# A change to a kernel

A Trainium2 kernel in raw Bass. Each change is traced through the code before it is run; then its result is given, and at the end why.

## The inputs

From the reference program:

~~~python
kernel_name = 'mk_cond_resid_d2_seqx_r8_217b00'
~~~

The reference program's inputs, by name, type and shape:

~~~text
x: float32 [32, 32, 512]
itok_Bx16_0_63: int32 [32, 16]
itok_B_207_1644: int32 [32]
itok_B_0_15: int32 [32]
L0_cond_Wq: float32 [4096, 512]
L0_cond_Wk: float32 [1024, 512]
L0_cond_Wv: float32 [1024, 512]
L0_cond_Wo: float32 [512, 4096]
L0_cond_q_norm_w: float32 [128]
L0_cond_k_norm_w: float32 [128]
L0_cond_k_cache: float32 [64, 32, 8, 128]
L0_cond_v_cache: float32 [64, 32, 8, 128]
L1_cond_weights: float32 [16, 32, 32]
~~~

## The kernel

This version passes the check below. Parts that the changes do not touch are left out, as marked.

~~~python
from contextlib import ExitStack
import numpy as np
import concourse.bass as bass
from concourse import mybir
F32 = mybir.dt.float32
F32R = mybir.dt.float32r
I32 = mybir.dt.int32
ALU = mybir.AluOpType
ACT = mybir.ActivationFunctionType
AX = mybir.AxisListType
P = 128
B, S, HID = 32, 32, 512
D, HQ, HK = 128, 32, 8
R = HQ // HK
PAGES, PSIZE, NPP = 64, 32, 16
CACHED = NPP * PSIZE
KEYS = CACHED + S
HALF = KEYS // 2
NPG = NPP + 1
TOK = B * S
TILES = TOK // P
BT = P // S
KC = HID // P
NC_ = 512
CHUNKS = 2 * HK * D // NC_ + HQ * D // NC_
EPS = 1e-6
# ... lines 27 to 32 stand in the diff
PI2_A = 6.28125
PI2_B = float(np.float32(np.floor((2 * np.pi - PI2_A) * 2.0 ** 20) / 2.0 ** 20))
PI2_C = float(np.float32(2 * np.pi - PI2_A - PI2_B))
class Unit:
    def __init__(self, base, j):
        self.base, self.j = base, j
    def back(self, n):
        return Unit(self.base, self.j - n)
    def n(self, plus=0):
        return self.base + (self.j + plus)
    def static(self):
        return isinstance(self.base, int)
    def within(self, end):
        return not self.static() or 0 <= self.n() < end
    def slot(self, k):
        return self.j % k
def wait(eng, sem, value):
    if not isinstance(value, int) or value > 0:
        eng.wait_ge(sem, value)
def waits(eng, passed, pairs):
    for sem, v in pairs:
        wait(eng, sem, v)
    eng.sem_inc(passed, 1)
class Scope:
    def __init__(self, nc):
        self.nc, self.ctx = nc, ExitStack()
    def sb(self, name, shape, dt=F32):
        return self.ctx.enter_context(self.nc.sbuf_tensor(name, shape, dt))
    def ps(self, name, shape, dt=F32):
# ... lines 62 to 96 stand in the diff
        q_rs = sb("q_rs", [P, TILES, HQ])
# ... lines 98 to 106 stand in the diff
        sq_done = sem("sq_done")
        ss_done, ms_done, rs_done = sem("ss_done"), sem("ms_done"), sem("rs_done")
        m2_done, add_done, rp_done = sem("m2_done"), sem("add_done"), sem("rp_done")
        t_done, t_evac = sem("t_done"), sem("t_evac")
        out_sent = [sem(f"out_sent{i}") for i in range(4)]
        const_set, table_step, scale_moved = sem("const_set"), sem("table_step"), sem("scale_moved")
        KU = 2 * TILES
# ... lines 114 to 120 left out
        def run(eng, step, lag):
# ... lines 122 to 125 left out
            with eng.Fori(2, pairs - 1) as pair:
                for j in range(TRIP):
                    step(Unit(pair * TRIP, j))
            for j in range(TRIP + lag):
                step(Unit((pairs - 1) * TRIP, j))
# ... lines 131 to 152 stand in the diff
                    return
                o = v.slot(4)
                wait(sp, t_evac, v.n(1))
                tile = v.j % TILES
                if kind(v) == "v":
                    chunk = v.n() // TILES
                    dst = v_f[tile * P:(tile + 1) * P, chunk * NC_:(chunk + 1) * NC_]
                    src = outb[:, o, :]
                else:
                    col = (v.base // TILES + (v.j // TILES - 2)) * P
                    dst = kq_f[tile * BT:(tile + 1) * BT, :, bass.ds(col, P)].rearrange("b d c -> d b c")
                    src = outb[:, o, :].rearrange("p (b c) -> p b c", b=BT)
                sp.dma_start(dst, src).then_inc(out_sent[o], 16)
            run(sp, step, 2)
            for o in range(4):
# ... lines 168 to 190 stand in the diff
                        tr = nc.tensor.transpose(TP[v.slot(4)][:, h * P:(h + 1) * P], rp[:, v.slot(4), h * D:(h + 1) * D], ident[:, :])
                    tr.then_inc(t_done, 1)
# ... lines 193 to 202 stand in the diff
                    if kind(u) == "v":
                        o = u.slot(4)
                        wait(act, out_sent[o], u.n(-o) * 4)
                        nc.scalar.copy(outb[:, o, :], bank[:, :]).then_inc(qp_read, 1)
                    else:
                        wait(act, ss_done, turned(u) - 1)
                        nc.scalar.activation(sq[:, u.slot(2), :], bank[:, :], ACT.Square).then_inc(sq_done, 1)
# ... lines 210 to 213 left out
                if v.within(NU):
# ... lines 215 to 217 left out
                    else:
# ... lines 219 to 222 left out
                        src = TP[v.slot(4)][:, :].rearrange("p (r b s) -> p r b s", b=BT, r=4)
# ... lines 224 to 226 left out
        def _(pool):
            nc.gpsimd.memset(minus_half[:, :], -0.5).then_inc(const_set, 1)
            pool.wait_ge(const_set, 1)
            def step(u):
                if kind(u) == "v":
                    return
                n, p2, qk = turned(u), u.slot(2), int(kind(u) == "k")
                tile = u.j % TILES
                wait(pool, qp_read, u.n(1))
                wait(pool, rp_done, n - 1)
                r, o = heads4(raw[:, p2, :]), heads4(m2[:, p2, :])
                for half in range(2):
                    a, c = half * 64, (1 - half) * 64
                    tt = nc.gpsimd.tensor_tensor(o[:, :, a:a + 64], r[:, :, c:c + 64],
                                                 rope_s[:, qk, tile:tile + 1, a:a + 64].to_broadcast([P, 4, 64]), ALU.mult)
                tt.then_inc(m2_done, 1)
                wait(pool, ms_done, n + 1)
                if qk:
                    rs = k_rs[:, p2, :]
# ... lines 246 to 252 stand in the diff
            link = [0]
            def then(ins):
                link[0] += 1
                ins.then_inc(table_step, 1)
                dve.wait_ge(table_step, link[0])
            def split_w_piece(slot, k, part, chunk):
# ... lines 259 to 271 stand in the diff
                then(nc.vector.tensor_scalar(turn[:, :, :], ang[:, :, :], 1 / (2 * np.pi), off, ALU.mult, ALU.add))
                then(nc.vector.tensor_scalar(turn[:, :, :], turn[:, :, :], MAGIC, MAGIC, ALU.add, ALU.subtract))
                then(nc.vector.scalar_tensor_tensor(t[:, :, :], turn[:, :, :], -PI2_A, ang[:, :, :], ALU.mult, ALU.add))
                then(nc.vector.scalar_tensor_tensor(t[:, :, :], turn[:, :, :], -PI2_B, t[:, :, :], ALU.mult, ALU.add))
                then(nc.vector.scalar_tensor_tensor(t[:, :, :], turn[:, :, :], -PI2_C, t[:, :, :], ALU.mult, ALU.add))
                if off:
# ... lines 278 to 302 stand in the diff
                    wait(dve, qp_read, u.n(1))
                    wait(dve, rp_done, n - 1)
                    nc.vector.tensor_tensor(heads4(m1[:, p2, :]), heads4(raw[:, p2, :]),
                                            rope_c[:, qk, tile:tile + 1, :].to_broadcast([P, 4, D]), ALU.mult).then_inc(m1_done, 1)
                nxt = Unit(u.base // TILES, u.j // TILES + 1)
                if not nxt.static() or nxt.n() < CHUNKS:
                    slot = (u.j // TILES + 1) % 2
                    if tile == 0:
                        wait(dve, w_in[slot], (nxt.base // 2 + (nxt.j // 2 + 1)) * 16)
                        wait(dve, mm_done, u.n())
                    split_w_piece(slot, tile // 2, tile % 2, nxt)
                if kind(u) == "v":
                    return
                wait(dve, sq_done, n + 1)
                wait(dve, rs_done, n - 1)
                nc.vector.reduce_sum(ss[:, p2, :], heads4(sq[:, p2, :]), AX.X).then_inc(ss_done, 1)
                wait(dve, ss_done, n + 1)
                nc.vector.tensor_scalar(ms[:, p2, :], ss[:, p2, :], 1.0 / D, EPS, ALU.mult, ALU.add).then_inc(ms_done, 1)
# ... lines 321 to 323 left out
                if qk:
                    nc.vector.tensor_tensor(m1[:, p2, :], m1[:, p2, :], m2[:, p2, :], ALU.add).then_inc(add_done, 1)
                    wait(dve, add_done, n + 1)
                    wait(dve, rs_done, n + 1)
                    nc.vector.tensor_tensor(heads4(rp[:, u.slot(4), :]), heads4(m1[:, p2, :]),
                                            k_rs[:, p2, :].unsqueeze(2).to_broadcast([P, 4, D]), ALU.mult).then_inc(rp_done, 1)
                else:
# ... lines 331 to 367 stand in the diff
        pn = sb("pn", [P, 2, KEYS])
        top_s = sb("top_s", [P, NS])
        nbias = sb("nbias", [P, NS])
        total = sb("total", [P, NS])
        rtotal = sb("rtotal", [P, NS])
        pT = sb("pT", [P, 2, 5 * P])
        o_out = sb("o_out", [P, 2, HK * P])
# ... lines 375 to 385 stand in the diff
        s_done, mask_done, max_done, bias_done = sem("s_done"), sem("mask_done"), sem("max_done"), sem("bias_done")
        exp_done, rec_done, pn_done = sem("exp_done"), sem("rec_done"), sem("pn_done")
        pt_done, pt_evac, pv_done, o_evac = sem("pt_done"), sem("pt_evac"), sem("pv_done"), sem("o_evac")
        o_sent = [sem("o_sent0"), sem("o_sent1")]
# ... lines 390 to 397 left out
        def batch(u):
            return (u.base // HK) + u.j // HK
        def trips(u, plus=1):
            return (u.base // TRIP) + (u.j // TRIP + plus)
# ... lines 402 to 441 stand in the diff
                if u.within(UNITS):
                    p2, p4 = u.slot(2), u.slot(NS)
# ... lines 444 to 447 left out
                    for half in range(2):
# ... lines 449 to 452 left out
                        mm = nc.tensor.matmul(out, q_lo[:, p4, :], k_hi[:, p4, ks], start=False, stop=True)
# ... lines 454 to 476 left out
        def _(act):
            def step(u):
                v = u.back(3)
                if v.within(UNITS):
                    wait(act, pt_done, v.n(1))
                    wait(act, pv_done, v.n(-1))
                    nc.scalar.copy(pT[:, v.slot(2), 0:4 * P], TPa[:, 0:4 * P])
                    nc.scalar.copy(pT[0:S, v.slot(2), 4 * P:5 * P], TPa[0:S, 4 * P:5 * P]).then_inc(pt_evac, 1)
                if u.within(UNITS):
                    wait(act, bias_done, u.n(1))
                    wait(act, pn_done, u.n(-3))
                    nc.scalar.activation(prob[:, u.slot(NS), :], score[:, u.slot(2), :], ACT.Exp,
                                         bias=nbias[:, u.slot(NS):u.slot(NS) + 1], scale=q_scale[:, bass.ds(u.n(), 1)],
                                         accum_out=total[:, u.slot(NS):u.slot(NS) + 1]).then_inc(exp_done, 1)
                w = u.back(4)
                if w.within(UNITS):
                    par, h = (w.j // HK) % 2, w.j % HK
                    if h == 0:
                        wait(act, o_sent[par], trips(w, 0) * 16)
                    wait(act, pv_done, w.n(1))
                    nc.scalar.copy(o_out[:, par, h * P:(h + 1) * P], OP[:, w.slot(2), 0:P]).then_inc(o_evac, 1)
# ... lines 498 to 513 stand in the diff
                    h, par = x.j % HK, (x.j // HK + 1) % 2
# ... lines 515 to 524 stand in the diff
                    waits(pool, pool_passed, landed + [(s_done, u.n(-3)), (klo_done, u.n(-3))])
                    nc.gpsimd.tensor_scalar(k_hi[:, p4, :].rearrange("p (n c) -> p n c", c=PSIZE),
                                            k_raw[:, par, :, h * PSIZE:(h + 1) * PSIZE], 1.0, 1.0, ALU.mult, ALU.mult).then_inc(khi_done, 1)
                v = u.back(4)
                if v.within(UNITS):
                    waits(pool, pool_passed, [(rec_done, v.n(1)), (pt_done, v.n(-1))])
                    nc.gpsimd.tensor_scalar(pn[:, v.slot(2), :], prob[:, v.slot(NS), :], rtotal[:, v.slot(NS):v.slot(NS) + 1], 1.0,
                                            ALU.mult, ALU.mult).then_inc(pn_done, 1)
# ... lines 533 to 545 stand in the diff
                    par, h, p4 = (u.j // HK) % 2, u.j % HK, u.slot(NS)
                    if h == 0:
                        wait(dve, q_in[par], trips(u) * 16)
                    wait(dve, s_done, u.n(-3))
                    nc.vector.tensor_copy(q_hi[:, p4, :], q_raw[:, par, h * P:(h + 1) * P]).then_inc(qhi_done, 1)
                    wait(dve, khi_done, u.n(1))
                    nc.vector.tensor_tensor(k_lo[:, p4, :].rearrange("p (n c) -> p n c", c=PSIZE),
                                            k_raw[:, par, :, h * PSIZE:(h + 1) * PSIZE],
                                            k_hi[:, p4, :].bitcast(F32).rearrange("p (n c) -> p n c", c=PSIZE), ALU.subtract).then_inc(klo_done, 1)
                    wait(dve, qhi_done, u.n(1))
                    nc.vector.tensor_tensor(q_lo[:, p4, :], q_raw[:, par, h * P:(h + 1) * P], q_hi[:, p4, :].bitcast(F32), ALU.subtract).then_inc(qlo_done, 1)
                v = u.back(2)
                if v.within(UNITS):
# ... lines 559 to 565 stand in the diff
                    nc.vector.tensor_tensor_reduce(score[:, v.slot(2), :].rearrange("p (a c) -> p a c", a=2), SP_[v.slot(2)][:, :, 0:HALF],
# ... lines 567 to 573 stand in the diff
                    wait(dve, exp_done, w.n(1))
# ... lines 575 to 586 stand in the diff
        w_lo = sb("wo_lo", [P, 2, HID], F32R)
        x_sb = sb("x_sb", [P, TILES, HID])
        y_sb = sb("y_sb", [P, TILES, HID])
# ... lines 590 to 600 stand in the diff
            with eng.Fori(1, HK // 2) as trip:
                for j in range(2 * R):
# ... lines 603 to 605 left out
        def _(sp):
            def load(par, g, before):
# ... lines 608 to 616 stand in the diff
            for b in range(B):
                c = sp.value_load(cond_sb[0:1, b:b + 1], min_val=0, max_val=15)
                q = (b % BT) * S
                sp.dma_start(blocks[q:q + S, b // BT, q:q + S], mix[bass.ds(c, 1)].rearrange("o c d -> c (o d)")).then_inc(mix_in, 16)
# ... lines 621 to 627 left out
            sp.wait_ge(stored, 16 * TILES)
        @block.gpsimd
        def _(pool):
            nc.gpsimd.memset(blocks[:, :, :], 0.0).then_inc(zeroed, 1)
        @block.vector
        def _(dve):
# ... lines 634 to 643 stand in the diff
                wait(dve, whi_done, u.n(1))
                nc.vector.tensor_tensor(w_lo[:, p2, :], w_raw[:, par, r, :], w_hi[:, p2, :].bitcast(F32), ALU.subtract)
                wait(dve, ohi_done, u.n(1))
                nc.vector.tensor_tensor(o_lo[:, p2, :].rearrange("p (b s) -> p b s", s=S), src,
# ... lines 648 to 659 stand in the diff
                p2 = u.slot(2)
                first = u.static() and u.n() == 0
                wait(pe, parts_done, u.n(1))
                for t in range(TILES):
# ... lines 664 to 674 stand in the diff
                nc.tensor.matmul(Y[t][:, :], blocks[:, t, :], x_sb[:, t, :], start=True, stop=True).then_inc(mix_done, 1)
def program(nc, xT, x_tok, w_all, woT, seq, seq_tile, pages, page_of_chunk, cond, q_w, k_w, kT, v_c, mix, inv_freq, sidx, iota, eye, out):
# ... lines 677 to 690 stand in the diff
    a = {k: np.asarray(v) for k, v in inputs.items()}
    cont = np.ascontiguousarray
    x = a["x"].reshape(TOK, HID)
    w_all = np.concatenate([a["L0_cond_Wv"], a["L0_cond_Wk"], a["L0_cond_Wq"]], axis=0)
# ... lines 695 to 701 left out
        "seq_tile": cont(a["itok_B_207_1644"].reshape(TILES, BT).T.reshape(-1)),
# ... lines 703 to 721 left out
~~~

## The check

Each version is built for the chip and then run in the instruction-level simulator with its race detector on. The run must end, and the outputs must be finite and agree with the reference within bounds. A version can fail by a data race, a semaphore race, a deadlock, NaN or inf, wrong values, a read of memory that it has not written, or a refusal by the build. The simulator fills memory that was never written with NaN and refuses most reads of bytes that still belong to an earlier tile.

## Change 1, to the kernel above

~~~diff
--- before.py
+++ after.py
@@ -27,6 +27,7 @@
 SCALE = 1.0 / float(np.sqrt(D))
 MASKED = -1e30
 UNITS = B * HK
+ATTN_IN = 16 * (3 + BT)
 VCH = CACHED // P
 TRIP = 16
 MAGIC = 1.5 * 2.0 ** 23
@@ -62,35 +63,76 @@
         return self.ctx.enter_context(self.nc.psum_tensor(name, shape, dt))
     def sem(self, name):
         return self.ctx.enter_context(self.nc.semaphore(name))
+class Shared(Scope):
+    def __init__(self, nc):
+        super().__init__(nc)
+        sb, sem = self.sb, self.sem
+        self.ident = sb("ident", [P, P])
+        self.q_scale = sb("q_scale", [P, UNITS])
+        self.q_nscale = sb("q_nscale", [P, UNITS])
+        self.table = sb("table", [1, B * NPP], I32)
+        self.page_i = sb("page_i", [P, B * VCH], I32)
+        self.slot_of_p = sb("slot_of_p", [P, 1])
+        self.v_row = sb("v_row", [P, B * VCH], I32)
+        self.row_now = sb("row_now", [P, 2, VCH], I32)
+        self.seq_i = sb("seq_i", [P, B], I32)
+        self.key = sb("key", [P, CACHED])
+        self.k_raw = sb("k_raw", [P, 2, NPG, HK * PSIZE])
+        self.v_raw = sb("v_raw", [P, 2, VCH, HK * D])
+        self.o_raw = sb("o_raw", [P, 2, B, R * S])
+        self.wo_raw = sb("wo_raw", [P, 2, R, HID])
+        self.attn_in, self.rows_done, self.row_set = sem("attn_in"), sem("rows_done"), sem("row_set")
+        self.k_in = [sem("k_in0"), sem("k_in1")]
+        self.v_in = [sem("v_in0"), sem("v_in1")]
+        self.o_in = [sem("o_in0"), sem("o_in1")]
+        self.wo_in = [sem("wo_in0"), sem("wo_in1")]
+def page_numbers(nc, table, b):
+    return nc.values_load_multi_w_load_instructions(table[0:1, bass.ds(b * NPP, NPP)], engines=(mybir.EngineType.SP,),
+                                                    min_val=0, max_val=PAGES - 1,
+                                                    skip_runtime_bounds_check_because="a page number is below PAGES, and the DMA that uses it is checked")[1]
+def gather_values(nc, sh, v_c, par, chunks):
+    for c in chunks:
+        nc.gpsimd.indirect_dma_start(sh.v_raw[:, par, c, :], None, v_c, bass.IndirectOffsetOnAxis(sh.row_now[:, par, c:c + 1], 0),
+                                     bounds_check=PAGES * PSIZE - 1).then_inc(sh.v_in[par], 16)
+def place_rows(nc, sh, b, par):
+    nc.gpsimd.tensor_copy(sh.row_now[:, par, :], sh.v_row[:, bass.ds(b * VCH, VCH)]).then_inc(sh.row_set, 1)
 def heads4(ap):
     return ap.rearrange("p (h d) -> p h d", d=D)
-def project(nc, top, xT, w_all, seq, inv_freq, sidx, q_w, k_w, kq_f, v_f, ident_d, ident, q_scale, q_nscale):
+def project(nc, sh, xT, w_all, seq_tile, seq, inv_freq, sidx, q_w, k_w, pages, page_of_chunk, kT, v_c, iota, ident_d, kq_f, v_f):
     s = Scope(nc)
     sb, sem = s.sb, s.sem
     with s.ctx:
-        x_raw = sb("x_raw", [P, KC, TOK])
+        def part(buf, at, n, shape, names):
+            dims = dict(zip(names[:-1], shape))
+            flat = buf.rearrange("p a b -> p (a b)")[:, at:at + n]
+            return flat.rearrange("p (%s) -> p %s" % (" ".join(names), " ".join(names)), **dims)
+        k0, k1, v1 = sh.k_raw[:, 0, :, :], sh.k_raw[:, 1, :, :], sh.v_raw[:, 1, :, :]
+        spare = sh.o_raw[:, :, :, :].rearrange("p a b c -> p a (b c)")
+        TD, TH = TILES * D, TILES * D // 2
+        x_raw = part(k0, 0, KC * TOK, [KC], "kt")
+        ident = sh.ident
         x_hi = sb("x_hi", [P, KC, TOK], F32R)
         x_lo = sb("x_lo", [P, KC, TOK], F32R)
-        w_raw = sb("w_raw", [P, 2, KC, NC_])
+        w_raw = sh.wo_raw
         w_hi = sb("w_hi", [P, 2, KC, NC_], F32R)
         w_lo = sb("w_lo", [P, 2, KC, NC_], F32R)
         pos_i = sb("pos_i", [P, TILES], I32)
         pos_f = sb("pos_f", [P, TILES])
-        s_of_p = sb("s_of_p", [P, 1])
         inv = sb("inv", [P, D // 2])
         wb = sb("wb", [P, 2, D])
-        ang = sb("ang", [P, TILES, D // 2])
-        turn = sb("turn", [P, TILES, D // 2])
-        sin_t = sb("sin_t", [P, TILES, D // 2])
-        cos_t = sb("cos_t", [P, TILES, D // 2])
-        rope_c = sb("rope_c", [P, 2, TILES, D])
-        rope_s = sb("rope_s", [P, 2, TILES, D])
-        sq = sb("sq", [P, 2, NC_])
-        raw = sb("raw", [P, 2, NC_])
-        m1 = sb("m1", [P, 2, NC_])
-        m2 = sb("m2", [P, 2, NC_])
-        rp = sb("rp", [P, 4, NC_])
-        outb = sb("outb", [P, 4, NC_])
+        ang = part(k1, 0, TH, [TILES], "td")
+        turn = part(k1, TH, TH, [TILES], "td")
+        sin_t = part(k1, 2 * TH, TH, [TILES], "td")
+        cos_t = part(k1, 3 * TH, TH, [TILES], "td")
+        rope_c = part(v1, 0, 2 * TD, [2, TILES], "qtd")
+        rope_s = part(v1, 2 * TD, 2 * TD, [2, TILES], "qtd")
+        sq = part(spare, 0, 2 * NC_, [2], "sn")
+        raw = part(spare, 2 * NC_, 2 * NC_, [2], "sn")
+        m1 = part(spare, 4 * NC_, 2 * NC_, [2], "sn")
+        m2 = part(spare, 6 * NC_, 2 * NC_, [2], "sn")
+        rp = part(spare, 8 * NC_, 4 * NC_, [4], "sn")
+        outb = part(spare, 12 * NC_, 4 * NC_, [4], "sn")
+        page_f = sb("page_f", [P, B * VCH])
         ss = sb("ss", [P, 2, 4])
         ms = sb("ms", [P, 2, 4])
         k_rs = sb("k_rs", [P, 2, 4])
@@ -98,9 +140,11 @@
         minus_half = sb("minus_half", [P, 4])
         QP = [s.ps(f"QP{i}", [P, NC_]) for i in range(4)]
         TP = [s.ps(f"TP{i}", [P, NC_]) for i in range(4)]
-        x_in, small_in, ident_in = sem("x_in"), sem("small_in"), sem("ident_in")
+        x_in, w0_in = [sem(f"x_in{k}") for k in range(KC)], [sem(f"w0_in{k}") for k in range(KC)]
+        small_in, ident_in, page_cast = sem("small_in"), sem("ident_in"), sem("page_cast")
         w_in = [sem("w_in0"), sem("w_in1")]
         x_hi_done, x_split = sem("x_hi_done"), sem("x_split")
+        w0_hi_done, w0_split = sem("w0_hi_done"), sem("w0_split")
         w_hi_done, w_split = sem("w_hi_done"), sem("w_split")
         tab, trig = sem("tab"), sem("trig")
         mm_done, qp_read, m1_done = sem("mm_done"), sem("qp_read"), sem("m1_done")
@@ -131,22 +175,44 @@
         block = s.ctx.enter_context(nc.Block())
         @block.sync
         def _(sp):
-            sp.dma_start(x_raw[:, :, :], xT).then_inc(x_in, 16)
-            sp.dma_start(w_raw[:, 0, :, :], w_all[0]).then_inc(w_in[0], 16)
+            for k in range(KC):
+                sp.dma_start(x_raw[:, k, :], xT[:, k, :]).then_inc(x_in[k], 16)
+                sp.dma_start(w_raw[:, 0, k, :], w_all[0][:, k, :]).then_inc(w0_in[k], 16)
             for bl in range(BT):
-                src = seq[bl * TILES:(bl + 1) * TILES].partition_broadcast(S)
+                src = seq_tile[bl * TILES:(bl + 1) * TILES].partition_broadcast(S)
                 sp.dma_start(pos_i[bl * S:(bl + 1) * S, :], src).then_inc(small_in, 16)
-            sp.dma_start(s_of_p[:, :], sidx).then_inc(small_in, 16)
+            sp.dma_start(sh.slot_of_p[:, :], sidx).then_inc(small_in, 16)
             sp.dma_start(inv[:, :], inv_freq.partition_broadcast(P)).then_inc(small_in, 16)
             sp.dma_start(wb[:, 0, :], q_w.partition_broadcast(P)).then_inc(small_in, 16)
             sp.dma_start(wb[:, 1, :], k_w.partition_broadcast(P)).then_inc(small_in, 16)
             sp.dma_start(ident[:, :], ident_d).then_inc(ident_in, 16)
             sp.dma_start(w_raw[:, 1, :, :], w_all[1]).then_inc(w_in[1], 16)
-            def step(u):
+            for g in range(BT):
+                sp.dma_start(sh.page_i[g * PSIZE:(g + 1) * PSIZE, :], page_of_chunk[g].partition_broadcast(PSIZE)).then_inc(sh.attn_in, 16)
+            sp.dma_start(sh.table[:, :], pages).then_inc(sh.attn_in, 16)
+            sp.dma_start(sh.seq_i[:, :], seq.partition_broadcast(P)).then_inc(sh.attn_in, 16)
+            sp.dma_start(sh.key[:, :], iota.partition_broadcast(P)).then_inc(sh.attn_in, 16)
+            early_page = [None] * NPP
+            def early_pages(u):
+                b, n = (u.n() - TRIP) // 8, u.j % 8 * 2
+                if n == 0:
+                    if b == 0:
+                        sp.wait_ge(sh.attn_in, ATTN_IN)
+                        sp.wait_ge(x_split, KC)
+                    else:
+                        sp.wait_ge(tab, 2)
+                    early_page[:] = page_numbers(nc, sh.table, b)
+                for i in (n, n + 1):
+                    sp.dma_start(sh.k_raw[:, b, i, :], kT[bass.ds(early_page[i], 1)].rearrange("o d c -> d (o c)")).then_inc(sh.k_in[b], 16)
+            def step(u):
+                if u.static() and TRIP <= u.n() < 2 * TRIP:
+                    early_pages(u)
                 if u.slot(TILES) == 2 and (not u.static() or u.n() // TILES + 2 < CHUNKS):
                     chunk = Unit(u.base // TILES, u.j // TILES)
                     slot = (u.j // TILES) % 2
-                    wait(sp, w_split, chunk.n(1))
+                    if chunk.static() and chunk.n() == 0:
+                        sp.wait_ge(w0_split, KC)
+                    wait(sp, w_split, chunk.n())
                     sp.dma_start(w_raw[:, slot, :, :], w_all[bass.ds(chunk.n(2), 1)].rearrange("o p k n -> p (o k) n")).then_inc(w_in[slot], 16)
                 v = u.back(2)
                 if not v.within(NU):
@@ -168,23 +234,26 @@
                 sp.wait_ge(out_sent[o], 16 * NU // 4)
         @block.tensor
         def _(pe):
-            pe.wait_ge(ident_in, 16)
-            pe.wait_ge(x_split, 1)
             def step(u):
                 if u.within(NU):
                     if u.slot(TILES) == 0:
-                        wait(pe, w_split, (u.n() // TILES if u.static() else u.base // TILES + u.j // TILES) + 1)
+                        wait(pe, w_split, u.base // TILES + u.j // TILES)
                     wait(pe, qp_read, u.n(-3))
                     tile, slot = u.j % TILES, (u.j // TILES) % 2
                     cols = slice(tile * P, (tile + 1) * P)
                     bank = QP[u.slot(4)]
                     for k in range(KC):
+                        if u.static() and u.n() == 0:
+                            pe.wait_ge(x_split, k + 1)
+                            pe.wait_ge(w0_split, k + 1)
                         nc.tensor.matmul(bank[:, :], x_hi[:, k, cols], w_hi[:, slot, k, :], start=(k == 0), stop=False)
                         nc.tensor.matmul(bank[:, :], x_hi[:, k, cols], w_lo[:, slot, k, :], start=False, stop=False)
                         mm = nc.tensor.matmul(bank[:, :], x_lo[:, k, cols], w_hi[:, slot, k, :], start=False, stop=(k == KC - 1))
                     mm.then_inc(mm_done, 1)
                 v = u.back(2)
                 if v.within(NU) and kind(v) != "v":
+                    if v.static() and v.n() == KU:
+                        pe.wait_ge(ident_in, 16)
                     wait(pe, rp_done, turned(v) + 1)
                     wait(pe, t_evac, v.n(-3))
                     for h in range(4):
@@ -193,10 +262,16 @@
             run(pe, step, 2)
         @block.scalar
         def _(act):
-            act.wait_ge(tab, 1)
-            nc.scalar.activation(sin_t[:, :, :], sin_t[:, :, :], ACT.Sin).then_inc(trig, 1)
-            nc.scalar.activation(cos_t[:, :, :], cos_t[:, :, :], ACT.Sin).then_inc(trig, 1)
-            def step(u):
+            for k in range(KC):
+                act.wait_ge(x_in[k], 16)
+                nc.scalar.copy(x_hi[:, k, :], x_raw[:, k, :]).then_inc(x_hi_done, 1)
+                act.wait_ge(w0_in[k], 16)
+                nc.scalar.copy(w_hi[:, 0, k, :], w_raw[:, 0, k, :]).then_inc(w0_hi_done, 1)
+            def step(u):
+                if u.static() and u.n() == 4:
+                    act.wait_ge(tab, 1)
+                    nc.scalar.activation(sin_t, sin_t, ACT.Sin).then_inc(trig, 1)
+                    nc.scalar.activation(cos_t, cos_t, ACT.Sin).then_inc(trig, 1)
                 if u.within(NU):
                     bank = QP[u.slot(4)]
                     wait(act, mm_done, u.n(1))
@@ -246,7 +321,11 @@
                 else:
                     rs = q_rs[:, tile, bass.ds((u.base // TILES + (u.j // TILES - 4)) * 4, 4)]
                 nc.gpsimd.tensor_tensor(rs, ms[:, p2, :], minus_half[:, :], ALU.pow).then_inc(rs_done, 1)
+            pool.wait_ge(sh.rows_done, 1)
+            place_rows(nc, sh, 0, 0)
+            pool.wait_ge(sh.row_set, 1)
             pool.wait_ge(tab, 2)
+            gather_values(nc, sh, v_c, 0, range(VCH))
             run(pool, step, 0)
         @block.vector
         def _(dve):
@@ -259,13 +338,18 @@
                 if part == 0:
                     nc.vector.tensor_copy(w_hi[:, slot, k, :], w_raw[:, slot, k, :]).then_inc(w_hi_done, 1)
                 else:
-                    wait(dve, w_hi_done, chunk.n() * KC + (k + 1))
+                    wait(dve, w_hi_done, chunk.n(-1) * KC + (k + 1))
                     ins = nc.vector.tensor_tensor(w_lo[:, slot, k, :], w_raw[:, slot, k, :], w_hi[:, slot, k, :].bitcast(F32), ALU.subtract)
                     if k == KC - 1:
                         ins.then_inc(w_split, 1)
+            for k in range(KC):
+                dve.wait_ge(x_hi_done, k + 1)
+                nc.vector.tensor_tensor(x_lo[:, k, :], x_raw[:, k, :], x_hi[:, k, :].bitcast(F32), ALU.subtract).then_inc(x_split, 1)
+                dve.wait_ge(w0_hi_done, k + 1)
+                nc.vector.tensor_tensor(w_lo[:, 0, k, :], w_raw[:, 0, k, :], w_hi[:, 0, k, :].bitcast(F32), ALU.subtract).then_inc(w0_split, 1)
             dve.wait_ge(small_in, 16 * (BT + 4))
             then(nc.vector.tensor_copy(pos_f[:, :], pos_i[:, :]))
-            then(nc.vector.tensor_scalar(pos_f[:, :], pos_f[:, :], s_of_p[:, :], None, ALU.add))
+            then(nc.vector.tensor_scalar(pos_f[:, :], pos_f[:, :], sh.slot_of_p[:, :], None, ALU.add))
             then(nc.vector.tensor_tensor(ang[:, :, :], pos_f[:, :].unsqueeze(2).to_broadcast([P, TILES, D // 2]),
                                          inv[:, :].unsqueeze(1).to_broadcast([P, TILES, D // 2]), ALU.mult))
             for t, off in ((sin_t, 0.0), (cos_t, 0.25)):
@@ -278,25 +362,24 @@
                     then(nc.vector.tensor_scalar(t[:, :, :], t[:, :, :], float(np.pi / 2), None, ALU.add))
                 then(nc.vector.tensor_scalar(t[:, :, :], t[:, :, :], 3.1415925, -3.1415925, ALU.min, ALU.max))
             nc.vector.memset(ms[:, :, :], 0.0).then_inc(tab, 1)
-            dve.wait_ge(x_in, 16)
-            nc.vector.tensor_copy(x_hi[:, :, :], x_raw[:, :, :]).then_inc(x_hi_done, 1)
-            dve.wait_ge(x_hi_done, 1)
-            nc.vector.tensor_tensor(x_lo[:, :, :], x_raw[:, :, :], x_hi[:, :, :].bitcast(F32), ALU.subtract).then_inc(x_split, 1)
-            dve.wait_ge(w_in[0], 16)
-            for k in range(KC):
-                for part in range(2):
-                    split_w_piece(0, k, part, Unit(0, 0))
-            dve.wait_ge(trig, 2)
-            for qk in range(2):
-                w1 = wb[:, qk:qk + 1, 0:64].to_broadcast([P, TILES, 64])
-                w2 = wb[:, qk:qk + 1, 64:128].to_broadcast([P, TILES, 64])
-                nc.vector.tensor_tensor(rope_c[:, qk, :, 0:64], cos_t[:, :, :], w1, ALU.mult)
-                nc.vector.tensor_tensor(rope_c[:, qk, :, 64:128], cos_t[:, :, :], w2, ALU.mult)
-                nc.vector.scalar_tensor_tensor(rope_s[:, qk, :, 0:64], sin_t[:, :, :], -1.0, w2, ALU.mult, ALU.mult)
-                last = nc.vector.tensor_tensor(rope_s[:, qk, :, 64:128], sin_t[:, :, :], w1, ALU.mult)
-            last.then_inc(tab, 1)
-            dve.wait_ge(tab, 2)
-            def step(u):
+            dve.wait_ge(sh.attn_in, ATTN_IN)
+            nc.vector.tensor_scalar(page_f[:, :], sh.page_i[:, :], float(PSIZE), sh.slot_of_p[:, :], ALU.mult, ALU.add).then_inc(page_cast, 1)
+            dve.wait_ge(page_cast, 1)
+            nc.vector.tensor_copy(sh.v_row[:, :], page_f[:, :]).then_inc(sh.rows_done, 1)
+            def rope_tables():
+                dve.wait_ge(trig, 2)
+                for qk in range(2):
+                    w1 = wb[:, qk:qk + 1, 0:64].to_broadcast([P, TILES, 64])
+                    w2 = wb[:, qk:qk + 1, 64:128].to_broadcast([P, TILES, 64])
+                    nc.vector.tensor_tensor(rope_c[:, qk, :, 0:64], cos_t[:, :, :], w1, ALU.mult)
+                    nc.vector.tensor_tensor(rope_c[:, qk, :, 64:128], cos_t[:, :, :], w2, ALU.mult)
+                    nc.vector.scalar_tensor_tensor(rope_s[:, qk, :, 0:64], sin_t[:, :, :], -1.0, w2, ALU.mult, ALU.mult)
+                    last = nc.vector.tensor_tensor(rope_s[:, qk, :, 64:128], sin_t[:, :, :], w1, ALU.mult)
+                last.then_inc(tab, 1)
+                dve.wait_ge(tab, 2)
+            def step(u):
+                if u.static() and u.n() == 6:
+                    rope_tables()
                 p2, tile = u.slot(2), u.j % TILES
                 if kind(u) != "v":
                     n, qk = turned(u), int(kind(u) == "k")
@@ -331,37 +414,28 @@
                     nc.vector.tensor_tensor(rp[:, u.slot(4), :], m1[:, p2, :], m2[:, p2, :], ALU.add).then_inc(rp_done, 1)
             run(dve, step, 0)
             dve.wait_ge(rs_done, (CHUNKS - 2) * TILES)
-            qs = q_scale[:, :].rearrange("p (t b k) -> p t b k", b=BT, k=HK)
+            qs = sh.q_scale[:, :].rearrange("p (t b k) -> p t b k", b=BT, k=HK)
             qr = q_rs[:, :, :].rearrange("p t (k r) -> p t k r", r=R)
             for bl in range(BT):
                 for r in range(R):
                     last = nc.vector.tensor_scalar(qs[r * S:(r + 1) * S, :, bl, :], qr[bl * S:(bl + 1) * S, :, :, r], SCALE, None, ALU.mult)
             last.then_inc(scale_moved, 1)
             dve.wait_ge(scale_moved, 1)
-            nc.vector.tensor_scalar(q_nscale[:, :], q_scale[:, :], -1.0, None, ALU.mult)
-def attend(nc, seq, pages, page_of_chunk, sidx, kT, v_c, iota, kq_f, v_f, o_f, ident, q_scale, q_nscale):
+            nc.vector.tensor_scalar(sh.q_nscale[:, :], sh.q_scale[:, :], -1.0, None, ALU.mult)
+def attend(nc, sh, kT, v_c, kq_f, v_f, o_f, woT):
     s = Scope(nc)
     sb, sem = s.sb, s.sem
     with s.ctx:
         NS = 4
-        CONST = 16 * (4 + BT)
-        k_raw = sb("k_raw", [P, 2, NPG, HK * PSIZE])
-        v_raw = sb("v_raw", [P, 2, VCH, HK * D])
+        k_raw, v_raw, ident, q_scale = sh.k_raw, sh.v_raw, sh.ident, sh.q_scale
+        k_in, v_in = sh.k_in, sh.v_in
         v_fresh = sb("v_fresh", [S, 2, HK * D])
         q_raw = sb("q_raw", [P, 2, HK * P])
         k_hi = sb("k_hi", [P, NS, KEYS], F32R)
         k_lo = sb("k_lo", [P, NS, KEYS], F32R)
         q_hi = sb("q_hi", [P, NS, P], F32R)
         q_lo = sb("q_lo", [P, NS, P], F32R)
-        table = sb("table", [1, B * NPP], I32)
-        page_i = sb("page_i", [P, B * VCH], I32)
-        page_f = sb("page_f", [P, B * VCH])
-        slot_of_p = sb("slot_of_p", [P, 1])
-        v_row = sb("v_row", [P, B * VCH], I32)
-        row_now = sb("row_now", [P, 2, VCH], I32)
-        seq_i = sb("seq_i", [P, B], I32)
         seq_f = sb("seq_f", [P, B])
-        key = sb("key", [P, CACHED])
         mask = sb("mask", [P, 2, KEYS])
         score = sb("score", [P, 2, KEYS])
         prob = sb("prob", [P, NS, KEYS])
@@ -375,11 +449,8 @@
         SP_ = [s.ps(f"scores{i}", [P, 2, 512]) for i in range(2)]
         TPa = s.ps("probsT", [P, 5 * P + 384])
         OP = s.ps("outT", [P, 2, 512])
-        const_in, seq_cast, mask_zero = sem("const_in"), sem("seq_cast"), sem("mask_zero")
-        rows_done, row_set = sem("rows_done"), sem("row_set")
+        seq_cast, mask_zero = sem("seq_cast"), sem("mask_zero")
         pool_passed, dve_passed = sem("pool_passed"), sem("dve_passed")
-        k_in = [sem("k_in0"), sem("k_in1")]
-        v_in = [sem("v_in0"), sem("v_in1")]
         vf_in = [sem("vf_in0"), sem("vf_in1")]
         q_in = [sem("q_in0"), sem("q_in1")]
         khi_done, klo_done, qhi_done, qlo_done = sem("khi_done"), sem("klo_done"), sem("qhi_done"), sem("qlo_done")
@@ -402,40 +473,44 @@
         block = s.ctx.enter_context(nc.Block())
         @block.sync
         def _(sp):
-            sp.dma_start(table[:, :], pages).then_inc(const_in, 16)
-            sp.dma_start(seq_i[:, :], seq.partition_broadcast(P)).then_inc(const_in, 16)
-            sp.dma_start(key[:, :], iota.partition_broadcast(P)).then_inc(const_in, 16)
-            sp.dma_start(slot_of_p[:, :], sidx).then_inc(const_in, 16)
-            for g in range(BT):
-                sp.dma_start(page_i[g * PSIZE:(g + 1) * PSIZE, :], page_of_chunk[g].partition_broadcast(PSIZE)).then_inc(const_in, 16)
-            sp.wait_ge(const_in, CONST)
-            def load(par, b, before):
-                _, page = nc.values_load_multi_w_load_instructions(table[0:1, bass.ds(b * NPP, NPP)], engines=(mybir.EngineType.SP,),
-                                                                   min_val=0, max_val=PAGES - 1,
-                                                                   skip_runtime_bounds_check_because="a page number is below PAGES, and the DMA that uses it is checked")
+            def load_fresh(par, b, before):
                 wait(sp, qlo_done, before)
                 sp.dma_start(q_raw[:, par, :], kq_f[bass.ds(b, 1), :, HK * S:].rearrange("o d c -> d (o c)")).then_inc(q_in[par], 16)
-                sp.wait_ge(const_in, CONST)
                 wait(sp, khi_done, before)
                 wait(sp, klo_done, before)
                 sp.dma_start(k_raw[:, par, NPP, :], kq_f[bass.ds(b, 1), :, 0:HK * S].rearrange("o d c -> d (o c)")).then_inc(k_in[par], 16)
+            def load_fresh_v(par, b, before):
+                wait(sp, pv_done, before)
+                sp.dma_start(v_fresh[:, par, :], v_f[bass.ds(b, 1)].rearrange("o s c -> s (o c)")).then_inc(vf_in[par], 16)
+            def load_pages(par, page):
                 for n in range(NPP):
                     sp.dma_start(k_raw[:, par, n, :], kT[bass.ds(page[n], 1)].rearrange("o d c -> d (o c)")).then_inc(k_in[par], 16)
-                wait(sp, pv_done, before)
-                sp.dma_start(v_fresh[:, par, :], v_f[bass.ds(b, 1)].rearrange("o s c -> s (o c)")).then_inc(vf_in[par], 16)
             def store(par, b, done):
                 wait(sp, o_evac, done)
                 sp.dma_start(o_f[bass.ds(b, 1)].rearrange("o d c -> d (o c)"), o_out[:, par, :]).then_inc(o_sent[par], 16)
+            def load_heads(first, last):
+                for par in range(2):
+                    sp.wait_ge(o_sent[par], 16 * last // 2)
+                for g in range(2):
+                    sp.dma_start(sh.o_raw[:, g, first:last, :], o_f[first:last, :, g * P:(g + 1) * P].rearrange("b d c -> d b c")).then_inc(sh.o_in[g], 16)
             for par in range(2):
-                load(par, par, 0)
+                load_fresh(par, par, 0)
+                load_fresh_v(par, par, 0)
+            for g in range(2):
+                sp.dma_start(sh.wo_raw[:, g, :, :], woT[g]).then_inc(sh.wo_in[g], 16)
+            sp.wait_ge(sh.attn_in, ATTN_IN)
             with sp.Fori(1, UNITS // TRIP) as trip:
                 for par in range(2):
-                    load(par, trip * 2 + par, trip * TRIP + (par - 1) * HK)
-                    store(par, trip * 2 + (par - 2), trip * TRIP + (par - 1) * HK)
+                    b, before = trip * 2 + par, trip * TRIP + (par - 1) * HK
+                    page = page_numbers(nc, sh.table, b)
+                    load_fresh(par, b, before)
+                    load_pages(par, page)
+                    load_fresh_v(par, b, before)
+                    store(par, trip * 2 + (par - 2), before)
+            load_heads(0, B - 2)
             for par in range(2):
                 store(par, B - 2 + par, UNITS + (par - 1) * HK)
-            for par in range(2):
-                sp.wait_ge(o_sent[par], 16 * B // 2)
+            load_heads(B - 2, B)
         @block.tensor
         def _(pe):
             def step(u):
@@ -498,16 +573,6 @@
             run(act, step, 4)
         @block.gpsimd
         def _(pool):
-            def gather(b, par, chunks):
-                for c in chunks:
-                    nc.gpsimd.indirect_dma_start(v_raw[:, par, c, :], None, v_c, bass.IndirectOffsetOnAxis(row_now[:, par, c:c + 1], 0),
-                                                 bounds_check=PAGES * PSIZE - 1).then_inc(v_in[par], 16)
-            def rows(b, par):
-                nc.gpsimd.tensor_copy(row_now[:, par, :], v_row[:, bass.ds(b * VCH, VCH)]).then_inc(row_set, 1)
-            pool.wait_ge(rows_done, 1)
-            rows(0, 0)
-            pool.wait_ge(row_set, 1)
-            gather(0, 0, range(VCH))
             def step(u):
                 x = u.back(HK)
                 if x.within(UNITS - HK) and x.j % HK < 3:
@@ -515,10 +580,10 @@
                     b = batch(x) + 1
                     if h == 0:
                         wait(pool, pv_done, x.n())
-                        rows(b, par)
+                        place_rows(nc, sh, b, par)
                     else:
-                        waits(pool, pool_passed, [(row_set, b + 1), (pv_done, x.n(-h))])
-                        gather(b, par, range((h - 1) * VCH // 2, h * VCH // 2))
+                        waits(pool, pool_passed, [(sh.row_set, b + 1), (pv_done, x.n(-h))])
+                        gather_values(nc, sh, v_c, par, range((h - 1) * VCH // 2, h * VCH // 2))
                 if u.within(UNITS):
                     par, h, p4 = (u.j // HK) % 2, u.j % HK, u.slot(NS)
                     landed = [(k_in[par], trips(u) * (16 * NPG))] if h == 0 else []
@@ -533,13 +598,10 @@
             run(pool, step, 4)
         @block.vector
         def _(dve):
-            dve.wait_ge(const_in, CONST)
-            nc.vector.tensor_scalar(page_f[:, :], page_i[:, :], float(PSIZE), slot_of_p[:, :], ALU.mult, ALU.add).then_inc(seq_cast, 1)
+            dve.wait_ge(sh.attn_in, ATTN_IN)
+            nc.vector.tensor_copy(seq_f[:, :], sh.seq_i[:, :]).then_inc(seq_cast, 1)
+            nc.vector.memset(mask[:, :, CACHED:KEYS], 0.0).then_inc(mask_zero, 1)
             dve.wait_ge(seq_cast, 1)
-            nc.vector.tensor_copy(v_row[:, :], page_f[:, :]).then_inc(rows_done, 1)
-            nc.vector.tensor_copy(seq_f[:, :], seq_i[:, :]).then_inc(seq_cast, 1)
-            nc.vector.memset(mask[:, :, CACHED:KEYS], 0.0).then_inc(mask_zero, 1)
-            dve.wait_ge(seq_cast, 2)
             dve.wait_ge(mask_zero, 1)
             def step(u):
                 if u.within(UNITS):
@@ -559,7 +621,7 @@
                     par, h, p4 = (v.j // HK) % 2, v.j % HK, v.slot(NS)
                     if h == 0:
                         wait(dve, max_done, v.n(-HK))
-                        nc.vector.tensor_scalar(mask[:, par, 0:CACHED], key[:, :], seq_f[:, bass.ds(batch(v), 1)], MASKED,
+                        nc.vector.tensor_scalar(mask[:, par, 0:CACHED], sh.key[:, :], seq_f[:, bass.ds(batch(v), 1)], MASKED,
                                                 ALU.is_ge, ALU.mult).then_inc(mask_done, 1)
                     masked = [(mask_done, batch(v) + 1)] if h == 0 else []
                     waits(dve, dve_passed, masked + [(s_done, v.n(1)), (exp_done, v.n(-1))])
@@ -567,7 +629,7 @@
                                                    mask[:, par, :].rearrange("p (a c) -> p a c", a=2), 1.0, -3e38, ALU.add, ALU.max,
                                                    accum_out=top_s[:, p4:p4 + 1]).then_inc(max_done, 1)
                     wait(dve, max_done, v.n(1))
-                    nc.vector.tensor_tensor(nbias[:, p4:p4 + 1], top_s[:, p4:p4 + 1], q_nscale[:, bass.ds(v.n(), 1)], ALU.mult).then_inc(bias_done, 1)
+                    nc.vector.tensor_tensor(nbias[:, p4:p4 + 1], top_s[:, p4:p4 + 1], sh.q_nscale[:, bass.ds(v.n(), 1)], ALU.mult).then_inc(bias_done, 1)
                 w = u.back(3)
                 if w.within(UNITS):
                     p4 = w.slot(NS)
@@ -575,12 +637,11 @@
                     wait(dve, pn_done, w.n(-3))
                     nc.vector.reciprocal(rtotal[:, p4:p4 + 1], total[:, p4:p4 + 1]).then_inc(rec_done, 1)
             run(dve, step, 3)
-def finish(nc, x_tok, woT, cond, mix, o_f, out):
+def finish(nc, sh, x_tok, woT, cond, mix, o_f, out):
     s = Scope(nc)
     sb, sem = s.sb, s.sem
     with s.ctx:
-        o_raw = sb("o_raw", [P, 2, B, R * S])
-        w_raw = sb("wo_raw", [P, 2, R, HID])
+        o_raw, w_raw, o_in, w_in = sh.o_raw, sh.wo_raw, sh.o_in, sh.wo_in
         o_hi = sb("o_hi", [P, 2, TOK], F32R)
         o_lo = sb("o_lo", [P, 2, TOK], F32R)
         w_hi = sb("wo_hi", [P, 2, HID], F32R)
@@ -590,11 +651,9 @@
         cond_sb = sb("cond_sb", [1, B], I32)
         blocks = sb("blocks", [P, TILES, P])
         Y = [s.ps(f"Y{i}", [P, HID]) for i in range(TILES)]
-        o_in = [sem("o_in0"), sem("o_in1")]
-        w_in = [sem("wo_in0"), sem("wo_in1")]
         x_in, cond_in, zeroed, mix_in = sem("x_tok_in"), sem("cond_in"), sem("zeroed"), sem("mix_in")
-        ohi_done, whi_done, parts_done, head_done = sem("ohi_done"), sem("whi_done"), sem("parts_done"), sem("head_done")
-        bank_done, res_done, mix_done, y_done, stored = sem("bank_done"), sem("res_done"), sem("mixed"), sem("y_done"), sem("stored")
+        ohi_done, whi_done, parts_done, tile_done = sem("ohi_done"), sem("whi_done"), sem("parts_done"), sem("tile_done")
+        res_done, mix_done, y_done, stored = sem("res_done"), sem("mixed"), sem("y_done"), sem("stored")
         def run(eng, step):
             for j in range(2 * R):
                 step(Unit(0, j))
@@ -608,9 +667,7 @@
                 wait(sp, parts_done, before)
                 sp.dma_start(o_raw[:, par, :, :], o_f[:, :, bass.ds(g * P, P)].rearrange("b d c -> d b c")).then_inc(o_in[par], 16)
                 sp.dma_start(w_raw[:, par, :, :], woT[bass.ds(g, 1)].rearrange("o r p n -> p (o r) n")).then_inc(w_in[par], 16)
-            load(0, 0, 0)
             sp.dma_start(cond_sb[:, :], cond).then_inc(cond_in, 16)
-            load(1, 1, 0)
             sp.dma_start(x_sb[:, :, :], x_tok.rearrange("(t p) n -> p t n", p=P)).then_inc(x_in, 16)
             sp.wait_ge(cond_in, 16)
             sp.wait_ge(zeroed, 1)
@@ -634,10 +691,9 @@
             def step(u):
                 par, r, p2 = (u.j // R) % 2, u.j % R, u.slot(2)
                 if r == 0:
-                    n = ((u.base // (2 * R)) + 1) * 16
-                    wait(dve, o_in[par], n)
-                    wait(dve, w_in[par], n)
-                wait(dve, head_done, u.n(-1))
+                    wait(dve, o_in[par], (u.base // (2 * R)) * 16 + 32)
+                    wait(dve, w_in[par], (u.base // (2 * R)) * 16 + 16)
+                wait(dve, tile_done, u.n(-1) * TILES)
                 src = o_raw[:, par, :, r * S:(r + 1) * S]
                 nc.vector.tensor_copy(w_hi[:, p2, :], w_raw[:, par, r, :]).then_inc(whi_done, 1)
                 nc.vector.tensor_copy(o_hi[:, p2, :].rearrange("p (b s) -> p b s", s=S), src).then_inc(ohi_done, 1)
@@ -648,12 +704,13 @@
                                         o_hi[:, p2, :].bitcast(F32).rearrange("p (b s) -> p b s", s=S), ALU.subtract).then_inc(parts_done, 1)
             run(dve, step)
             dve.wait_ge(x_in, 16)
-            for t in range(TILES):
-                dve.wait_ge(bank_done, t + 1)
-                nc.vector.tensor_tensor(x_sb[:, t, :], x_sb[:, t, :], Y[t][:, :], ALU.add).then_inc(res_done, 1)
-            for t in range(TILES):
-                dve.wait_ge(mix_done, t + 1)
-                nc.vector.tensor_tensor(y_sb[:, t, :], x_sb[:, t, :], Y[t][:, :], ALU.add).then_inc(y_done, 1)
+            for t in range(TILES + 2):
+                if t < TILES:
+                    dve.wait_ge(tile_done, (HQ - 1) * TILES + t + 1)
+                    nc.vector.tensor_tensor(x_sb[:, t, :], x_sb[:, t, :], Y[t][:, :], ALU.add).then_inc(res_done, 1)
+                if t >= 2:
+                    dve.wait_ge(mix_done, t - 1)
+                    nc.vector.tensor_tensor(y_sb[:, t - 2, :], x_sb[:, t - 2, :], Y[t - 2][:, :], ALU.add).then_inc(y_done, 1)
         @block.tensor
         def _(pe):
             def step(u):
@@ -664,11 +721,8 @@
                     cols = slice(t * P, (t + 1) * P)
                     nc.tensor.matmul(Y[t][:, :], o_hi[:, p2, cols], w_hi[:, p2, :], start=first, stop=False, skip_group_check=True)
                     nc.tensor.matmul(Y[t][:, :], o_hi[:, p2, cols], w_lo[:, p2, :], start=False, stop=False, skip_group_check=True)
-                    mm = nc.tensor.matmul(Y[t][:, :], o_lo[:, p2, cols], w_hi[:, p2, :], start=False, stop=True, skip_group_check=True)
-                mm.then_inc(head_done, 1)
+                    nc.tensor.matmul(Y[t][:, :], o_lo[:, p2, cols], w_hi[:, p2, :], start=False, stop=True, skip_group_check=True).then_inc(tile_done, 1)
             run(pe, step)
-            pe.wait_ge(head_done, HQ)
-            pe.sem_inc(bank_done, TILES)
             pe.wait_ge(mix_in, 16 * B)
             for t in range(TILES):
                 pe.wait_ge(res_done, t + 1)
@@ -677,14 +731,11 @@
     kq_f = nc.dram_tensor("kq_fresh", [B, D, HK * S + HK * P], F32).ap()
     v_f = nc.dram_tensor("v_fresh_all", [B, S, HK * D], F32).ap()
     o_f = nc.dram_tensor("heads_out", [B, D, HK * P], F32).ap()
-    top = Scope(nc)
-    with top.ctx:
-        ident = top.sb("ident", [P, P])
-        q_scale = top.sb("q_scale", [P, UNITS])
-        q_nscale = top.sb("q_nscale", [P, UNITS])
-        project(nc, top, xT, w_all, seq_tile, inv_freq, sidx, q_w, k_w, kq_f, v_f.rearrange("b s c -> (b s) c"), eye, ident, q_scale, q_nscale)
-        attend(nc, seq, pages, page_of_chunk, sidx, kT, v_c, iota, kq_f, v_f, o_f, ident, q_scale, q_nscale)
-        finish(nc, x_tok, woT, cond, mix, o_f, out)
+    sh = Shared(nc)
+    with sh.ctx:
+        project(nc, sh, xT, w_all, seq_tile, seq, inv_freq, sidx, q_w, k_w, pages, page_of_chunk, kT, v_c, iota, eye, kq_f, v_f.rearrange("b s c -> (b s) c"))
+        attend(nc, sh, kT, v_c, kq_f, v_f, o_f, woT)
+        finish(nc, sh, x_tok, woT, cond, mix, o_f, out)
 def kernel(**inputs):
     import concourse.bacc as _bacc
     from concourse.bass_utils import run_bass_kernel_spmd as _run
~~~

### Trace

1. Hunks in order.
- `ATTN_IN = 16 * (3 + BT)` = 112.
- New `Shared` scope: `k_raw`, `v_raw`, `o_raw`, `wo_raw`, constants and their semaphores now live through all three phases; helpers for page numbers and gathers.
- `project`: `x_raw`, `ang`, `rope_c`, `sq`, `rp`, `outb` and others become views of shared buffers; `w_raw = sh.wo_raw`; new `x_in[k]`, `w0_in[k]`, `w0_hi_done`, `w0_split`.
- SP: chunk 0 is loaded in four pieces on `w0_in[k]`; constants and pages are fetched early; the wait before a weight reload changes.
- PE: per-k waits for unit 0; `w_split` target lowered by one; `ident_in` wait moved.
- ACT: makes `x_hi` and chunk 0's `w_hi`; the sines move to unit 4.
- Pool: first gather moved here. DVE: chunk 0 split leaves `split_w_piece`; rope tables move to unit 6.
- `attend`: constants removed, first pages and gather removed, `load_heads` and `wo_in` loads added.
- `finish`: first loads removed, `tile_done` replaces `head_done` and `bank_done`, final adds interleaved.

2. Do the views fit? `k_raw[:, 0]` holds 17*256 = 4352 floats and `x_raw` needs 4*1024 = 4096. On `k1`, four tables of 512 use 2048. On `v1`, `rope_c` and `rope_s` use 2048 each, exactly 4096. `o_raw` has 2*32*128 = 8192 floats: four buffers of 1024 and two of 2048, exactly 8192. `wo_raw` is [P, 2, 4, 512], the shape `w_raw` had. No view overlaps another.

3. Does SBUF still hold it? Shared is 34816 + 32768 + 32768 + 16384 + 7844 = 124580 bytes per partition. `attend` adds about 73152, making 197732. The Trainium skill's SBUF page gives about 208 KiB usable, or 212992. `project` adds about 68 KiB and `finish` about 61 KiB. Space closes with roughly 15 KB left.

4. Start of `project`. SP issues all constant DMAs with no wait, so `attn_in` reaches 4 + 3 = 7 times 16 = 112, and `small_in` reaches 16*(4+4). ACT waits `x_in[k]` and `w0_in[k]`, copies, and increments; DVE waits `x_hi_done` k+1 and `w0_hi_done` k+1, then makes the low parts and increments `x_split` and `w0_split` to 4. The load of each piece has its own semaphore. PE's unit 0 waits `x_split` k+1 and `w0_split` k+1 before each k. This opening runs through.

5. Can the early page loads overwrite live tables? NU = 12*8 = 96, TRIP 16, and `Fori(2, pairs - 1)` implies that units 16 to 31 are static. For b = 0, SP waits `x_split` KC, which follows both readers of `x_raw` (ACT through `x_hi_done`, DVE directly). For b = 1 it waits `tab` 2, after the last rope instruction reading `sin_t` and `cos_t`. The Pool gather writes `v_raw[:, 0]`, while the rope tables sit in `v_raw[:, 1]`. Both orders close.

6. Does the moved sine deadlock? ACT at unit 4 waits `tab` 1, which DVE sets before its steps. DVE at unit 6 waits `trig` 2. ACT needs `mm_done` for units 0 to 3, and PE's units 0 to 7 depend on chunk 0 only. Units 0 to 5 on DVE need `w_in[1]` at 16, which SP issued. No cycle here.

7. The weight semaphores after chunk 0 left the common path. Old counts: `w_in[0]` received 16 from chunk 0, then 16 from chunk 2. `w_split` received one per chunk including chunk 0. The diff rewrites the `w_split` users: PE waits `u.base // TILES + u.j // TILES`, SP waits `chunk.n()`, and `w_hi_done` is waited at `chunk.n(-1) * KC + (k + 1)`. Each target drops by one chunk, matching the missing chunk 0 increments.

8. Was `w_in[0]` lowered too? Chunk 0's DMAs now end in `.then_inc(w0_in[k], 16)`, so the first increment of `w_in[0]` is chunk 2's load. The consumer lies in DVE's step, between the hunk that ends at line 302 and the one that starts at 331, so no hunk touches it:
`wait(dve, w_in[slot], (nxt.base // 2 + (nxt.j // 2 + 1)) * 16)`.
- Units 0 to 7: nxt = chunk 1, slot 1, target (0 + 1)*16 = 16. Chunk 1's load still uses `w_in[1]`, so this is met.
- Unit 8: nxt = chunk 2, slot 0, target (1 + 1)*16 = 32. Only chunk 2's load, issued by SP at unit 2, has reached `w_in[0]`: value 16.

9. Can a later load supply the other 16? The next increment of `w_in[0]` is chunk 4's load, issued by SP at unit 18 (chunk 2, `u.slot(TILES) == 2`). Before it stands `wait(sp, w_split, chunk.n())` with value 2. `w_split` counts chunk 1 as 1 and chunk 2 as 2. Chunk 2's split is performed by DVE in units 8 to 15, behind the wait at unit 8 for 32. SP waits for DVE, and DVE waits for SP. At unit 10 SP loads chunk 3, but that raises `w_in[1]` only.

10. Could an unprinted line raise `w_in[0]`? The old total for chunk 2 was exactly 16 + 16 from printed DMAs, and SP's block through its weight load is printed in full. Nothing printed supplies the other 16.

11. The other engines then stop as well. PE at unit 16 waits `w_split` 2. ACT stops at `mm_done` 17. SP reaches its unit 18, having passed unit 16's `x_split` wait, and stops there. `project` never ends, so `attend` is not entered.

12. Remaining places, briefly. In `attend`, `k_in[par]` still totals 16*17 for the first batch: 16 early pages plus the fresh one. In `finish`, `o_in[g]` receives two increments from `load_heads`, and DVE's `+ 32` matches; `wo_in` receives one, and `+ 16` matches. `tile_done` totals 32*8, and the last head's targets are 31*8 + t + 1. These counts agree.

13. Ranking: steps 8 and 9 form a cycle met on every schedule, at DVE unit 8 and SP unit 18. Nothing found before it races or reads unwritten bytes. The forecast is a hang: DVE waits for 32 on `w_in[0]`, which can only stand at 16.

Verdict before the run: it deadlocks (chance of passing: 3 in 100).

### Result

The version deadlocked.

~~~text
DeadlockException: Deadlock detected!
simulate(): machine quiescent with 13 timeline(s) still parked — deadlock:
  Core 0: ACT waits for PE, PE waits for DVE, DVE waits for SP, SP waits for ACT.
  The program has branches, so an instruction said to be still to come may never run.
  Core 0: ACT is stuck at I-1876 (Activation, kernel.py:284): mm_done (Sem132) is 16 and must be >= 17. PE I-805 (Matmult, kernel.py:251) would add 1, but comes 12 instructions after I-793, where PE is stuck; 47 more instructions would add to it.
  Core 0: PE is stuck at I-793 (EventSemaphore, just before kernel.py:249): w_split (Sem129) is 1 and must be >= 2. DVE I-2963 (TensorTensor, kernel.py:342) would add 1, but comes 8 instructions afte
~~~

## Trying a fix

Steps 8 and 9 found this: `w_in[0]` stands at 16 while DVE wants 32 for chunk 2. Hence PE's `w_split` is 1, not 2, and ACT's `mm_done` 16, not 17. The cut message has SP waiting for ACT, likely on `t_evac`. Slot 0's target must drop by 16.

~~~diff
--- before.py
+++ after.py
@@ -392,5 +392,5 @@
                     slot = (u.j // TILES + 1) % 2
                     if tile == 0:
-                        wait(dve, w_in[slot], (nxt.base // 2 + (nxt.j // 2 + 1)) * 16)
+                        wait(dve, w_in[slot], (nxt.base // 2 + (nxt.j // 2 + slot)) * 16)
                         wait(dve, mm_done, u.n())
                     split_w_piece(slot, tile // 2, tile % 2, nxt)
~~~

Slot 0 now waits 16 for chunk 2 and 32 for chunk 4, while slot 1 keeps 16 and 32 for chunks 1 and 3, matching the loads. SP's `w_split` wait still separates successive loads on one semaphore. The expression stays valid for symbolic bases, and no space changes. The risk is a second fault hidden beyond unit 8, in the shared buffers or the later phases, but their printed counts agree. Chance of passing: 89 in 100.

The patched version gave wrong values.

~~~text
output 0 (32, 32, 512): relative error 5.902e-01 (under 2e-2 is asked for); farthest at (28, 23, 36): 5.876584053039551 for -4.830441474914551
~~~

### A second try, on top of the first

The first try's fault is gone: the run now ends, and another fault that the deadlock hid shows as a relative error of 5.902e-01. `attend` fills both slots of `wo_raw` with `sp.dma_start(sh.wo_raw[:, g, :, :], woT[g])`. The destination runs partition, head, column. The surviving load in `finish` names the source dims `"o r p n -> p (o r) n"`, so `woT[g]` runs head, partition, column. Both hold 4*128*512 elements, so the copy pairs them flat and puts weight rows on wrong partitions and heads for groups 0 and 1. Counts and bytes written are unaffected. The line that the change added must reorder its source as `finish` does. `w_all[0]` needs nothing: its dims already begin `p k n`.

~~~diff
--- before.py
+++ after.py
@@ -498,5 +498,5 @@
                 load_fresh_v(par, par, 0)
             for g in range(2):
-                sp.dma_start(sh.wo_raw[:, g, :, :], woT[g]).then_inc(sh.wo_in[g], 16)
+                sp.dma_start(sh.wo_raw[:, g, :, :], woT[g].rearrange("r p n -> p r n")).then_inc(sh.wo_in[g], 16)
             sp.wait_ge(sh.attn_in, ATTN_IN)
             with sp.Fori(1, UNITS // TRIP) as trip:
~~~

Groups 0 and 1 get the same source order as groups 2 to 7, so each partition receives its own row of each of the four heads. The DMA, its destination and its increment of 16 are unchanged, so no wait or space total moves. The innermost run is 512 contiguous floats. The remaining risk is a further wrong value elsewhere in the moved loads, but their printed shapes and targets agree. Chance of passing: 95 in 100.

The patched version passed the check.

Both hunks cure their faults: the first try's run ended without the deadlock, and the second brought the values within bounds. Neither adds a wait or gives up a part of the change, so the early loads stay. The run does not show the second hunk alone, nor behaviour on a chip, where the patched version was not run. That groups 2 to 7 go through `finish`'s `load` rests partly on left-out calls.

## Why change 1 failed

Two rules decide the case, both from the code. A wait target must be reachable from the increments ahead of it. Before the change `w_in[0]` got chunk 0's increment as well as chunk 2's, so the count fitted. The Trainium skill's page on hangs lists unsatisfiable semaphore waits as a cause, so a chip would hang too (not run).

The second rule is that source and destination of a copy must name their dims in the same order. An equal element count does not show that. Before the change these groups were loaded through `load` in `finish`, whose `rearrange` put the partition first. A semaphore count cannot reveal a permuted source; the comparison with the reference did.

The trace in hindsight. Steps 8 and 9 decided the deadlock: the target of 32 against a `w_in[0]` of 16, with chunk 4's load out of reach.

Step 11, "SP reaches its unit 18 … and stops there", is false: SP waits for ACT, likely on `t_evac` before that unit. Step 13's "SP unit 18" and step 9's two-party cycle err likewise; the reported ring is ACT, PE, DVE, SP.

Step 6, "PE's units 0 to 7 depend on chunk 0 only", is too narrow: units 4 to 7 also wait `qp_read` 1 to 4, which ACT's units 0 to 3 supply.

Step 5's static units 16 to 31 lean on partly left-out `run` lines. Step 12 counts `wo_in` rightly but does not check the axis order of `woT[g]`, and so missed the second fault, which the first try's run brought out.

To carry over. When one load is moved from a shared semaphore to new ones, recompute the target of every remaining wait on the old semaphore, including waits that the diff does not touch, and walk the first reuse of each slot. When a load is rewritten at a new place, compare the order of its dims with the old access pattern as well as its counts.
